# A change to a kernel

A Trainium2 kernel in raw Bass. Each change is traced through the code before it is run; then its result is given, and at the end why.

## The inputs

The reference program's inputs, by name, type and shape:

~~~text
x: float32 [3125, 96]
src: int32 [100000]
dst: int32 [100000]
edge_attr_16: float32 [100000, 16]
L0_gnn_bias1: float32 [96]
L0_gnn_bias2: float32 [96]
L0_gnn_gamma: float32 [96]
L0_gnn_beta: float32 [96]
L1_gnn_W_self1: float32 [96, 96]
L1_gnn_W_neigh1: float32 [96, 96]
L1_gnn_b1: float32 [96]
L1_gnn_W_self2: float32 [96, 96]
L1_gnn_W_neigh2: float32 [96, 96]
L1_gnn_b2: float32 [96]
L2_gnn_W1: float32 [96, 96]
L2_gnn_att_src1: float32 [96]
L2_gnn_att_dst1: float32 [96]
L2_gnn_b1: float32 [96]
L2_gnn_W2: float32 [96, 96]
L2_gnn_att_src2: float32 [96]
L2_gnn_att_dst2: float32 [96]
L2_gnn_b2: float32 [96]
L2_gnn_gn_weight: float32 [96]
L2_gnn_gn_bias: float32 [96]
L2_gnn_gn_mean_scale: float32 [96]
~~~

## The kernel

This version passes the check below. Parts that the changes do not touch are left out, as marked.

~~~python
from collections import namedtuple
from contextlib import ExitStack, contextmanager
import concourse.bass as bass
from concourse import mybir
F32, F16 = mybir.dt.float32, mybir.dt.float16
I32 = mybir.dt.int32
ALU = mybir.AluOpType
ACT = mybir.ActivationFunctionType
AX = mybir.AxisListType.X
P = 128
N = 3125
E = 100000
C = 96
# ... lines 14 to 16 left out
G = 5
NG = NT // G
# ... lines 19 to 74 left out
def semaphores(nc, k, phase, names):
    held = namedtuple(phase, names)(*[nc.alloc_semaphore(f"{phase}_{n}") for n in names.split()])
# ... lines 77 to 83 left out
def flat(ap):
    return ap.rearrange("p a b -> p (a b)")
# ... lines 86 to 88 left out
def centre_rows(nc, k, dve, g, centred):
    return dve.tensor_tensor(tiles(k.H, g), tiles(k.X, g), across(group(k.mean0, g)), ALU.subtract).then_inc(centred, 1)
# ... lines 91 to 103 left out
def build_adjacency(nc, k, d, c):
    def sb(name, shape, dt):
        return c.enter_context(nc.sbuf_tensor(name, shape, dt))
    def sem(name):
        k.held.append(nc.alloc_semaphore(name))
# ... lines 109 to 223 left out
    def _(dve):
# ... lines 225 to 269 left out
        def hot(load, q):
# ... lines 271 to 273 left out
            dve.tensor_tensor(hot_row[:, h, :, :].rearrange("p n (a b) -> p n a b", b=2),
# ... lines 275 to 277 left out
                              .to_broadcast([P, QUAD * WT, P // 2, 2]), ALU.is_equal).then_inc(hot_ready, 1)
            for b in range(WT - 1):
                at = first + b * QUAD
                dve.tensor_tensor(hot_codes(h, b).rearrange("p w (a b) -> p w a b", b=2),
# ... lines 282 to 284 left out
                                  .to_broadcast([P, QUAD, WIDE[b] // 2, 2]), ALU.is_equal).then_inc(hot_ready, 1)
# ... lines 286 to 354 left out
    def _(pe):
        n = NS // SLICES
        def keep_busy(times):
            for _ in range(times):
                nc.tensor.matmul(keys_ps[:, 0:NW], bound[:, 0:P], bound[:, :], start=True, stop=True)
# ... lines 360 to 443 left out
    def _(act):
# ... lines 445 to 448 left out
        nc.scalar.activation(dst_scaled, dst, ACT.Copy, scale=HALF * NT).then_inc(scaled_ready, 1)
        act.wait_ge(rows_ready, 1)
        nc.scalar.activation(row_f, row_i, ACT.Copy).then_inc(rows_f_ready, 1)
# ... lines 452 to 484 left out
        for p in range(PAIRS):
# ... lines 486 to 490 left out
            nc.scalar.activation(k.ADJ[:, :, 2 * p * W:2 * (p + 1) * W].rearrange("p t (b o) -> p t b o", o=W),
                                 counts_of(2 * (p % HELD), 2), ACT.Copy, scale=UNIT).then_inc(stored, 1)
# ... lines 493 to 498 left out
        with act.If(again):
            act.sem_inc(g_stored, 1)
            with act.Fori(0, NW) as w:
                act.wait_ge(g_window_done, w + 1)
                nc.scalar.activation(k.ADJ[:, :, bass.ds(w * W, W)].unsqueeze(2),
                                     counts_of(0, 1), ACT.Copy, scale=UNIT).then_inc(g_stored, 1)
# ... lines 505 to 513 left out
BC = C + 1
BIG = 3.0e38
BN_EPS = GN_EPS = 1e-5
def tiles(ap, g, n=G):
    return ap[:, g * n:(g + 1) * n, :] if isinstance(g, int) else ap[:, bass.ds(g * n, n), :]
def group(ap, g):
    return ap[:, g * G:(g + 1) * G]
# ... lines 521 to 526 left out
def pe_aggregate(k, nc, pe, s, y, y_ready, reads, cols, after, drained=None, between=None, delayed=False):
# ... lines 528 to 553 left out
def keep_busy(nc, k, bank, times):
    for _ in range(times):
        nc.tensor.matmul(k.ps[:, bank, 0:P], k.ident_h[:, :], k.ident_h[:, :], start=True, stop=True)
def act_high(nc, k, g, high, y):
    nc.scalar.activation(part(y, 0, g), tiles(k.H, g), ACT.Copy, scale=SCALE).then_inc(high, 1)
def dve_low(nc, k, dve, g, high, y_ready, y):
    dve.wait_ge(high, g + 1)
    nc.vector.scalar_tensor_tensor(out=part(y, 1, g), in0=tiles(k.H, g), scalar=SCALE, in1=part(y, 0, g), op0=ALU.mult,
                                   op1=ALU.subtract).then_inc(y_ready, 1)
# ... lines 563 to 570 left out
def row_variance(nc, k, dve, s, g):
    dve.wait_ge(s.row_moments, G * (g + 1))
    dve.tensor_scalar(group(k.row_dev, g), tiles(k.moments, g)[:, :, 1], LN_EPS, None, ALU.add).then_inc(s.variance, 1)
def row_scales(nc, k, dve, s, g):
    dve.wait_ge(s.deviation, g + 1)
    dve.reciprocal(group(k.row_scale, g), group(k.row_dev, g)).then_inc(s.row_scale, 1)
    dve.wait_ge(s.row_scale, g + 1)
    nc.vector.scalar_tensor_tensor(out=group(k.row_shift, g), in0=tiles(k.moments, g)[:, :, 0], scalar=-1.0,
                                   in1=group(k.row_scale, g), op0=ALU.mult, op1=ALU.mult).then_inc(s.row_shift, 1)
def act_row_deviation(nc, k, act, s, g):
    act.wait_ge(s.variance, g + 1)
    nc.scalar.activation(group(k.row_dev, g), group(k.row_dev, g), ACT.Sqrt).then_inc(s.deviation, 1)
# ... lines 583 to 606 left out
def measure(nc, k, dve, tiles_turned, measured, n):
# ... lines 608 to 610 left out
    dve.bn_stats(k.column_stats[:, n, :], flat(k.ps[0:C, :, :])[:, at:at + nodes]).then_inc(measured, 1)
# ... lines 612 to 614 left out
def convolutions(nc, k, d, c, block):
    s = semaphores(nc, k, "c1", "chain vectors columns centred value high "
                   "y_ready summed emptied in_clipped in_root factor h_ready tiles_turned measured var_h dev_h affine gated back")
    u = semaphores(nc, k, "c2", "value high y_ready summed emptied added biased next_high next_y " + ROW_NAMES)
    w = semaphores(nc, k, "weights", "loads turned copied")
    bias, bias2 = (k.work[:, n * C:(n + 1) * C] for n in range(2))
    gamma, beta, mean, var, less, dev, scale, shift = (k.columns[:, n:n + 1] for n in range(8))
# ... lines 622 to 625 left out
    turned, logits = k.ps[0:C, 3, 256:256 + 2 * C], k.ps[0:C, 3, 256 + 2 * C:260 + 2 * C]
# ... lines 627 to 644 left out
    def _(dve):
# ... lines 646 to 660 left out
        def finish(n, first, end):
            dve.wait_ge(s.in_root, n + 1)
            chain(dve.reciprocal(k.in_norm[:, first:end], k.in_norm[:, first:end]))
            dve.tensor_scalar(k.in_norm[:, first:end], k.in_norm[:, first:end], 1 / (SCALE * UNIT), None, ALU.mult).then_inc(s.factor, 1)
            dve.wait_ge(s.factor, n + 1)
# ... lines 666 to 670 left out
        for j in range(NT):
# ... lines 672 to 674 left out
            add_parts(nc, k, tiles(k.H, j, 1), j % G).then_inc(s.emptied, 1)
# ... lines 676 to 692 left out
        dve.wait_ge(w.turned, 4)
        for n in range(2):
            dve.tensor_copy(k.att_weights[n][:, 0:C], turned[:, n * C:(n + 1) * C]).then_inc(w.copied, 1)
# ... lines 696 to 699 left out
        nc.vector.scalar_tensor_tensor(out=shift, in0=less, scalar=scale, in1=beta, op0=ALU.mult, op1=ALU.add).then_inc(s.affine, 1)
        for g in range(NG):
            dve.wait_ge(s.back, g + 1)
            dve.tensor_tensor(tiles(k.H, g), back(g), across(group(k.out_norm, g)), ALU.mult).then_inc(u.value, 1)
# ... lines 704 to 712 left out
        for j in range(NT + 6):
            if j < NT:
                dve.wait_ge(u.summed, j + 1)
                add_parts(nc, k, tiles(k.H, j, 1), j % G).then_inc(u.emptied, 1)
# ... lines 717 to 735 left out
        for n, (first, end) in enumerate(zip((0, *FINISHED), FINISHED)):
# ... lines 737 to 763 left out
    def _(pe):
# ... lines 765 to 772 left out
        pe.wait_ge(s.high, 1)
# ... lines 774 to 779 left out
        for n in range(2):
            nc.tensor.transpose(turned[:, n * C:(n + 1) * C], w_in[:, n, :], k.ident[0:C, 0:C]).then_inc(w.turned, 1)
            nc.tensor.matmul(logits[:, 2 * n:2 * n + 2], w_in[:, n, :], a_in[:, n, :], start=True, stop=True).then_inc(w.turned, 1)
# ... lines 783 to 798 left out
def sage(nc, k, d, c, block):
    names = "high summed emptied agg_ready turned copied product added "
    s = semaphores(nc, k, "sg1", names + "chain inputs parts_ready total_ready bound bound_root weights relu biased")
    u = semaphores(nc, k, "sg2", names + "y_ready stored x_stored adj_stored " + ROW_NAMES)
# ... lines 803 to 811 left out
    b1_column, parts, size = work(C, 1), work(C, 2), work(P, 4)
    k.residual_stored, k.x_stored, k.adj_stored, k.h_ready, k.x_added = u.stored, u.x_stored, u.adj_stored, u.normal, u.added
    TURNED, PRODUCT = 5, 6
    @block.sync
    def _(sp):
# ... lines 817 to 822 left out
        for g in range(NG):
            sp.dma_start(d.kept_adj[g * G * P:(g + 1) * G * P, :].rearrange("(t p) q -> p t q", p=P), tiles(k.ADJ, g)).then_inc(u.adj_stored, 16)
        for g in range(NG):
            sp.wait_ge(u.normal, G * (g + 1))
            sp.dma_start(tiles(d.residual, g), tiles(k.H, g)).then_inc(u.stored, 16)
            if g == NG - 2:
                sp.wait_ge(u.added, NT)
                sp.dma_start(d.kept_x, k.X).then_inc(u.x_stored, 16)
        sp.wait_ge(s.inputs, 7 * 16)
    @block.vector
    def _(dve):
# ... lines 834 to 836 left out
        chain(dve.tensor_reduce(parts[:, 0:1], w_squares, axis=AX, op=ALU.add))
# ... lines 838 to 840 left out
        def weights():
            dve.wait_ge(s.total_ready, 1)
            dve.tensor_scalar(size[:, 0:1], k.ps[:, PRODUCT, 0:1], 2.0, 1e-30, ALU.mult, ALU.add).then_inc(s.bound, 1)
            dve.wait_ge(s.bound_root, 1)
            chain(dve.reciprocal(size[:, 2:3], size[:, 1:2]))
            chain(dve.tensor_scalar(b1[:, :], b1[:, :], size[:, 2:3], None, ALU.mult))
            dve.tensor_scalar(w1[:, :], w1[:, :], size[0:C, 2:3], None, ALU.mult).then_inc(s.weights, 1)
            dve.tensor_scalar(w2[:, :], w2[:, :], size[0:C, 1:2], None, ALU.mult).then_inc(s.weights, 1)
        def mean_of(j, v):
            out = A[:, j % 3, :]
            dve.wait_ge(v.summed, j + 1)
            if j >= 3:
                dve.wait_ge(v.turned, j - 2)
# ... lines 854 to 856 left out
        def output_1(j):
            dve.wait_ge(s.product, j + 1)
            dve.tensor_tensor(k.H[:, j, :], k.ps[:, PRODUCT + j % 2, 0:C], b1[:, :], ALU.add).then_inc(s.added, 1)
        weights()
        for j in range(NT + 2):
# ... lines 862 to 865 left out
            if BIASED_FROM <= j < BIASED_FROM + NG:
# ... lines 867 to 869 left out
                dve.tensor_tensor(tiles(k.X, g), tiles(k.X, g), down(b2[:, :], G), ALU.add).then_inc(s.biased, 1)
            if j >= 2 * G and j % G == 0:
                dve_low(nc, k, dve, j // G - 2, s.high, u.y_ready, k.Y)
        dve_low(nc, k, dve, NG - 1, s.high, u.y_ready, k.Y)
# ... lines 874 to 891 left out
    def _(act):
        act.wait_ge(s.bound, 1)
        nc.scalar.activation(size[:, 1:2], size[:, 0:1], ACT.Sqrt).then_inc(s.bound_root, 1)
        def copy_turned(j, v):
            act.wait_ge(v.turned, j + 1)
            if j >= 2:
                act.wait_ge(v.product, j - 1)
            nc.scalar.activation(HT[:, j % 2, :], k.ps[0:C, TURNED, 0:2 * P], ACT.Copy).then_inc(v.copied, 1)
        def relu(g):
            act.wait_ge(s.added, G * (g + 1))
            nc.scalar.activation(tiles(k.H, g), tiles(k.H, g), ACT.Relu).then_inc(s.relu, 1)
            act.wait_ge(s.relu, g + 1)
            act_high(nc, k, g, s.high, k.Y)
# ... lines 905 to 918 left out
    def _(pe):
        def turn(j, v):
# ... lines 921 to 924 left out
            nc.tensor.transpose(k.ps[0:C, TURNED, P:2 * P], k.H[:, j, :], k.ident[:, :]).then_inc(v.turned, 1)
# ... lines 926 to 946 left out
        first, second = step(s, w1), step(u, w2)
# ... lines 948 to 952 left out
def load_destinations(k, d, sp, ch, done):
    sp.dma_start(k.spare[:, ch % 2 * G * P:(ch % 2 + 1) * G * P].rearrange("p (t q) -> p t q", q=P),
                 d.a_dst[ch * G:(ch + 1) * G, :].unsqueeze(0).to_broadcast([P, G, P])).then_inc(done, 16)
def prepare_attention(nc, k, d, c, block, name, layer):
    first = layer == 0
    s = semaphores(nc, k, name, "chain turned copied leaked product emptied_d emptied_a exp_ready t_ready high_ready low_ready "
                   "sized ad_turned ad_copied ad_stored row_0 row_1 extremes ex_turned ex_diag ex_rows looped diagonal_kept")
# ... lines 960 to 966 stand in the diff
        HT += [flat(k.H[0:C, :, :])[:, G * BC + a * G * P:G * BC + (a + 1) * G * P] for a in range(2)]
# ... lines 968 to 976 stand in the diff
        return k.ps[:, 4 + g % 2, 0:G * (C + 2)].rearrange("p (t f) -> p t f", f=C + 2)
    @block.sync
    def _(sp):
        if first:
# ... lines 981 to 988 left out
        for ch in range(2):
            load_destinations(k, d, sp, ch, k.row_ready[ch])
        if first:
            sp.wait_ge(k.residual_stored, NG * 16)
            sp.wait_ge(s.diagonal_kept, 2 * 16)
    @block.vector
    def _(dve):
        chain = Chain(dve, s.chain)
        def evict(g):
# ... lines 998 to 1021 stand in the diff
            for from_tile, end, blocks in diagonal(k, 0, NT):
                dve.tensor_tensor(blocks, blocks, k.loops_h[:, :].unsqueeze(1).to_broadcast([P, end - from_tile, P]),
                                  ALU.add).then_inc(s.looped, 1)
        def leaky(g):
            dve.wait_ge(s.copied, g + 1)
            h = HT[g % len(HT)]
            nc.vector.scalar_tensor_tensor(out=h, in0=h, scalar=0.01, in1=h, op0=ALU.mult, op1=ALU.max).then_inc(s.leaked, 1)
        if not first:
            for g in range(len(HT)):
# ... lines 1031 to 1040 stand in the diff
        dve.wait_ge(s.emptied_d, NG)
        chain.later(dve.tensor_scalar(k.s3[:, :], k.a_s[:, :], -1.0, None, ALU.mult))
        chain(dve.tensor_scalar(k.s2[:, :], k.a_d[:, :], -1.0, None, ALU.mult))
        chain.later(dve.tensor_tensor(k.s2[:, :], k.s2[:, :], k.a_d[:, :], ALU.max))
        chain.later(dve.tensor_reduce(ext[:, 0:1], k.a_s[:, :], axis=AX, op=ALU.max))
        chain.later(dve.tensor_reduce(ext[:, 1:2], k.s3[:, :], axis=AX, op=ALU.max))
        largest(dve, NG - 1)
        dve.wait_ge(s.sized, NG)
# ... lines 1049 to 1066 stand in the diff
            act.preload_act_table(ACT.Exp)
        def factor(g):
            act.wait_ge(s.emptied_d, g + 1)
            for a, scale in ((0, 1.0), (1, SLOPE)):
                nc.scalar.activation(group(factors[a], g), group(k.a_s, g), ACT.Exp, scale=scale).then_inc(s.exp_ready, 1)
# ... lines 1072 to 1083 stand in the diff
                                            function, scale=scale, bias=shift)
            return last
        if not first:
            act.wait_ge(k.affine, 1)
            for g in range(len(HT)):
                normalised(g, HT[g], ACT.Identity, k.scale, k.shift).then_inc(s.copied, 1)
            act.preload_act_table(ACT.Exp)
        for g in range(NG):
            if first:
                act.wait_ge(s.turned, g + 1)
                if g >= 2:
                    act.wait_ge(s.product, g - 1)
                nc.scalar.activation(HT[g % 2], turned_banks(g), ACT.Copy).then_inc(s.copied, 1)
            elif g == 1:
                act.wait_ge(s.product, 1)
                normalised(NG - 1, HT[0], ACT.Identity, k.scale, k.shift).then_inc(s.copied, 1)
            if g >= 1:
# ... lines 1101 to 1114 stand in the diff
            pe.wait_ge(k.h_ready, G * (g + 1))
            if g >= 2:
                pe.wait_ge(s.copied, g - 1)
            for t in range(G):
                last = nc.tensor.transpose(turned_banks(g)[:, t * P:(t + 1) * P], k.H[:, g * G + t, :], k.ident[:, :])
            last.then_inc(s.turned, 1)
        def multiply(g):
            pe.wait_ge(s.copied if first else s.leaked, g + 1)
            if g >= 2:
                pe.wait_ge(s.emptied_d, g - 1)
                pe.wait_ge(s.emptied_a, g - 1)
# ... lines 1126 to 1129 left out
        def busy_until(bank, *events):
            for event, count, times in events:
                pe.wait_ge(event, count)
                keep_busy(nc, k, bank, times)
        for g in range(NG + 1):
# ... lines 1135 to 1138 left out
            if g >= 1:
                multiply(g - 1)
                if first:
                    keep_busy(nc, k, 7, 6)
# ... lines 1143 to 1158 left out
FEATURE_SCALE = 8.0
# ... lines 1160 to 1163 left out
OWN, UNBRANCHED = 4, 2
# ... lines 1165 to 1172 left out
def load_back(k, d, sp):
    for g in range(NG):
        sp.dma_start(tiles(k.R, g), tiles(d.residual, g)).then_inc(k.r_back, 16)
    for g in range(NG):
        sp.dma_start(tiles(k.X, g), tiles(d.kept_x, g)).then_inc(k.x_back, 16)
def diagonal(k, first, end):
    adj = flat(k.ADJ[:, :, :])
    full = min(end, NT - 1)
    most = adj[:, first * (NP + P):full * (NP + P)].rearrange("p (t q) -> p t q", q=NP + P)[:, :, 0:P]
    return [(first, full, most)] + ([(full, NT, adj[:, full * (NP + P):NT * NP].unsqueeze(1))] if end == NT else [])
# ... lines 1183 to 1188 left out
    for first, end, blocks in diagonal(k, m * G, (m + 1) * G):
# ... lines 1190 to 1192 left out
def turn_chunk(k, d, sp, m, first=0, end=NG):
# ... lines 1194 to 1196 left out
def attend(nc, k, d, name, b, last=False, passed=()):
    with ExitStack() as c:
        t = semaphores(nc, k, name, "chain exact_max over_ready under_ready used bank_done first_out both_out z_ready sum_ready "
                       "h_written row_0 row_1 exact_larger step_ready vectors tiles_turned measured")
        exact_names = "chain max_ready max_turned uv_ready diag_ready rows_ready exp_ready prob_ready used out_copied out_turned small h_written larger"
        s = namedtuple(name + "_exact", exact_names)(*t[0:len(exact_names.split())])
        own = c.enter_context(nc.sbuf_tensor(f"{name}_masks", [P, OWN * SLOT], F32))
# ... lines 1204 to 1206 left out
        vectors = c.enter_context(nc.sbuf_tensor(f"{name}_vectors", [P, 3 * CHUNK + G], F32))
        peak, u, v = (vectors[:, n * CHUNK:(n + 1) * CHUNK] for n in range(3))
        rz = vectors[:, 3 * CHUNK:]
        block = c.enter_context(nc.Block())
# ... lines 1211 to 1215 left out
        def exact_vector(dve):
# ... lines 1217 to 1233 left out
            def shifts(ch, n):
                dve.wait_ge(s.max_turned, ch + 1)
                ad, pk, uu, vv = k.a_d[:, nodes(ch, n)], peak[:, 0:n], u[:, 0:n], v[:, 0:n]
                chain(dve.tensor_reduce(pk, k.ps[:, TURN, 0:n * P].rearrange("p (b q) -> p b q", q=P), axis=AX, op=ALU.max))
# ... lines 1238 to 1240 left out
                chain(dve.tensor_tensor(uu, ad, pk, ALU.subtract))
                nc.vector.scalar_tensor_tensor(out=vv, in0=ad, scalar=SLOPE, in1=pk, op0=ALU.mult,
                                               op1=ALU.subtract).then_inc(s.uv_ready, 1)
            def larger(ch, i, e, n):
                dve.wait_ge(s.exp_ready, ch * NT + (i + 1))
# ... lines 1246 to 1260 left out
            def write(ch, n):
# ... lines 1262 to 1264 left out
                out = k.H[:, nodes(ch, n), :]
                dve.tensor_tensor(out, sums[:, :, 0:C], rz[:, 0:n].unsqueeze(2).to_broadcast([P, n, C]), ALU.mult).then_inc(s.h_written, 1)
# ... lines 1267 to 1270 left out
            chain(dve.memset(k.Hg[:, :, C:C + 1], 1.0))
# ... lines 1272 to 1275 left out
            chain(nc.vector.scalar_tensor_tensor(out=k.unscale[:, 1:2], in0=ext[:, 7:8], scalar=-1.0, in1=ext[:, 17:18],
                                                 op0=ALU.mult, op1=ALU.subtract))
# ... lines 1278 to 1294 left out
        def exact_gpsimd(pool):
            for row_in in k.row_ready:
                pool.wait_ge(row_in, 16)
            def diagonals(ch, n):
                pool.wait_ge(s.uv_ready, ch + 1)
                for a, of in ((0, u), (1, v)):
                    pool.tensor_tensor(diag[:, a, 0:n * P].rearrange("p (b q) -> p b q", q=P),
                                       k.ident[:, :].unsqueeze(1).to_broadcast([P, n, P]),
                                       of[:, 0:n].unsqueeze(2).to_broadcast([P, n, P]), ALU.mult).then_inc(s.diag_ready, 1)
            with pool.Fori(0, CHUNKS) as ch:
                diagonals(ch, CHUNK)
        def exact_scalar(act):
            def exponentials(ch, n):
                act.wait_ge(s.rows_ready, ch + 1)
                for i in range(NT):
# ... lines 1310 to 1313 left out
                    nc.scalar.activation(exp_v[:, e, 0:n * P], k.ps[:, ROWS_V, 0:n * P], ACT.Exp,
                                         bias=k.a_s5[:, i:i + 1]).then_inc(s.exp_ready, 1)
                act.wait_ge(s.used, (ch + 1) * NT + 2)
                nc.scalar.activation(out_sb[0:C + 1, 0:n * P], k.ps[0:C + 1, OUT, 0:n * P], ACT.Copy).then_inc(s.out_copied, 1)
            with act.Fori(0, CHUNKS) as ch:
                exponentials(ch, CHUNK)
        def exact_tensor(pe):
# ... lines 1321 to 1336 left out
            def products(ch, n):
                for i in range(NT):
                    pe.wait_ge(s.prob_ready, ch * NT + (i + 1))
                    nc.tensor.matmul(k.ps[0:C + 1, OUT, 0:n * P], k.Hg[:, i, 0:C + 1], prob[:, i % 2, 0:n * P],
                                     start=i == 0, stop=i == NT - 1).then_inc(s.used, 1)
            def chunk(ch, n):
                turn_maxima(ch, n)
                rows(ch, n)
                products(ch, n)
# ... lines 1346 to 1351 left out
        features = (k.G1, k.G2)
        dead, free_h = flat(k.Hg), flat(k.H[:, :, :])
        row = [k.spare[:, n * WIDTH:(n + 1) * WIDTH] for n in range(2)]
        parts = dead[:, SLOT:SLOT + G * 2 * BC].rearrange("p (t f) -> p t f", f=2 * BC)
        steps = NG * NT
        units = []
        for ch in range(NG):
            sizes = [1] * SINGLES[ch] + [MOST_TILES] * ((NT - SINGLES[ch]) // MOST_TILES)
            units += [(ch, sum(sizes[:n]), size) for n, size in enumerate(sizes)]
        unit_at = [u for u, (ch, first, n) in enumerate(units) for i in range(n)]
        def end_of(u):
            ch, first, n = units[u]
            return ch * NT + first + n
        def mask_slots():
            slots = [(own[:, SLOT * n:SLOT * (n + 1)], NG) for n in range(OWN)]
# ... lines 1367 to 1370 left out
            for u in range(len(units)):
                m = min((m for m in range(len(slots)) if units[u][0] < slots[m][1]), key=lambda m: held_to[m])
                given.append((slots[m][0], held_to[m]))
                held_to[m] = end_of(u)
            return given
        over_slots = mask_slots()
        def step_of(x):
            at = (x - (end_of(unit_at[x]) - units[unit_at[x]][2])) * MASK
            return over_slots[unit_at[x]][0][:, at:at + MASK].bitcast(mybir.dt.bfloat16)
        def masks(u, dt):
            return over_slots[u][0][:, 0:units[u][2] * MASK].bitcast(dt).rearrange("p (n q) -> p n q", q=WIDTH)
        def over_of(x):
            return masks(unit_at[x], F16)[:, x - end_of(unit_at[x]) + units[unit_at[x]][2], :]
# ... lines 1384 to 1388 left out
        def counts_of(u):
            ch, first, n = units[u]
# ... lines 1391 to 1410 left out
        def small_vector(dve):
            def over(u):
                ch, first, n = units[u]
                dve.wait_ge(t.step_ready, end_of(u))
# ... lines 1415 to 1417 left out
            def under(u):
                dve.wait_ge(t.over_ready, u + 1)
                dve.tensor_tensor(counts_of(u), counts_of(u), masks(u, F16), ALU.subtract).then_inc(t.under_ready, 1)
            def add(ch, q):
                j = ch * G + q
                dve.wait_ge(t.first_out, j + 1)
                dve.tensor_tensor(parts[:, q, :], parts[:, q, :], bank_of(j)[:, 2 * BC:4 * BC], ALU.add).then_inc(t.both_out, 1)
            def write(ch):
                out = tiles(k.H, ch)
                dve.wait_ge(t.both_out, (ch + 1) * G)
                dve.tensor_tensor(parts[:, :, 0:BC], parts[:, :, 0:BC], parts[:, :, BC:2 * BC], ALU.add).then_inc(t.sum_ready, 1)
# ... lines 1429 to 1431 left out
                dve.tensor_tensor(out, parts[:, :, 0:C], rz[:, 0:G].unsqueeze(2).to_broadcast([P, G, C]), ALU.mult).then_inc(t.h_written, 1)
            over(0)
            for u, (ch, first, n) in enumerate(units):
# ... lines 1435 to 1439 left out
                if u + 1 < len(units):
# ... lines 1441 to 1455 left out
        def step(act, x):
            ch, i = divmod(x, NT)
            if i == 0:
                act.wait_ge(k.row_ready[ch] if ch < 2 else (t.row_0, t.row_1)[ch % 2], 16 * max(ch // 2, 1))
# ... lines 1460 to 1465 stand in the diff
                j = ch * G + q
                if ch and q == 0:
                    act.wait_ge(t.h_written, ch)
                if q < G - 1:
# ... lines 1470 to 1472 left out
                nc.scalar.activation(parts[:, q, :], bank_of(j)[:, 0:2 * BC], ACT.Copy, scale=k.in_norm[:, j:j + 1]).then_inc(t.first_out, 1)
# ... lines 1474 to 1482 left out
        def small_tensor(pe):
            def product(ch, i, q):
# ... lines 1485 to 1487 left out
                nc.tensor.matmul(bank[:, 0:2 * BC], over_of(x)[:, q * P:(q + 1) * P], features[0][:, i, :], start=i == 0, stop=False)
                return nc.tensor.matmul(bank[:, 2 * BC:4 * BC], under_of(x)[:, q * P:(q + 1) * P], features[1][:, i, :], start=False,
                                        stop=i == NT - 1)
            def use(ch, i, blocks):
# ... lines 1492 to 1494 left out
                for q in blocks:
                    j = ch * G + q
                    if i == 0 and j >= BANKS:
                        pe.wait_ge(t.both_out, j + 1 - BANKS)
                    end = product(ch, i, q)
                    if q == G - 1:
# ... lines 1501 to 1507 stand in the diff
                        use(ch, i, blocks)
                end = NT - (BEHIND if ch < NG - 1 else BEHIND_LAST)
                for i in range(AHEAD, end):
                    use(ch, i, range(G))
# ... lines 1512 to 1524 left out
        def _(sp):
# ... lines 1526 to 1535 left out
                    for m in range(NG - 1):
                        sp.sem_inc(k.adj_first, 16)
                        sp.sem_inc(k.adj_back[m], 16 * reloads(m))
            with sp.Else():
                small_sync(sp)
# ... lines 1541 to 1549 stand in the diff
        @block.gpsimd
        def _(pool):
            if passed:
                nc.clear_and_free_semaphores(passed)
            wide = pool.value_load(k.wide[0:1, 0:1], min_val=0, max_val=1)
            with pool.If(wide):
                pool.wait_ge(t.step_ready, UNBRANCHED)
# ... lines 1557 to 1562 stand in the diff
            with act.If(wide):
                exact_scalar(act)
            with act.Else():
                small_scalar(act)
# ... lines 1567 to 1573 left out
def graph_norm(nc, k, d, c, block, name):
    s = semaphores(nc, k, name, "chain var_h dev_h affine")
    mean, var, offset, unit, scale, shift, dev, less = (k.columns[:, n:n + 1] for n in range(4, 12))
    k.affine, k.scale, k.shift = s.affine, scale, shift
    @block.vector
    def _(dve):
# ... lines 1580 to 1589 left out
        chain(dve.reciprocal(scale, dev))
        chain(dve.tensor_tensor(scale, scale, k.norm_weight, ALU.mult))
        nc.vector.scalar_tensor_tensor(out=shift, in0=offset, scalar=scale, in1=k.norm_beta, op0=ALU.mult,
# ... lines 1593 to 1600 left out
def last_norm(nc, k, d, c, block):
    s = semaphores(nc, k, "last", "scaled raised lifted bent added measured row_moments variance deviation row_scale row_factor row_shift "
                   "normal high y_ready unscaled summed emptied final stored")
    R = k.R
    held = flat(k.H[:, :, :])
    turned = [held[0:C, g * G * P:(g + 1) * G * P] for g in range(3)] + [k.spare[0:C, g * G * P:(g + 1) * G * P] for g in range(2)]
# ... lines 1607 to 1614 left out
    def _(dve):
        def lift(g):
            dve.wait_ge(s.raised, g + 1)
            dve.wait_ge(k.r_back, 16 * NG)
            dve.tensor_tensor(flat(tiles(R, g)), raised(g), flat(tiles(R, g)), ALU.add).then_inc(s.lifted, 1)
        def bend(g):
            dve.wait_ge(s.lifted, g + 1)
            nc.vector.scalar_tensor_tensor(out=tiles(R, g), in0=tiles(R, g), scalar=LEAK, in1=tiles(R, g),
                                           op0=ALU.mult, op1=ALU.max).then_inc(s.bent, 1)
        def add(g):
            dve.wait_ge(s.bent, g + 1)
            dve.wait_ge(k.x_back, 16 * NG)
            dve.tensor_tensor(tiles(k.X, g), tiles(k.X, g), tiles(R, g), ALU.add).then_inc(s.added, 1)
# ... lines 1628 to 1638 left out
        def scales(g):
            dve.wait_ge(s.deviation, g + 1)
            dve.reciprocal(group(k.row_dev, g), group(k.row_dev, g)).then_inc(s.row_factor, 1)
            dve.wait_ge(s.row_factor, g + 1)
            dve.tensor_tensor(group(k.row_scale, g), group(k.row_dev, g), group(k.dis, g), ALU.mult).then_inc(s.row_scale, 1)
            dve.wait_ge(s.row_scale, g + 1)
            nc.vector.scalar_tensor_tensor(out=group(k.row_shift, g), in0=tiles(k.moments, g)[:, :, 0], scalar=-1.0,
                                           in1=group(k.row_scale, g), op0=ALU.mult, op1=ALU.mult).then_inc(s.row_shift, 1)
        def low(g):
            dve.wait_ge(s.high, g + 1)
            nc.vector.scalar_tensor_tensor(out=part(k.Y, 1, g), in0=tiles(R, g), scalar=SCALE, in1=part(k.Y, 0, g), op0=ALU.mult,
                                           op1=ALU.subtract).then_inc(s.y_ready, 1)
# ... lines 1651 to 1655 left out
        for g in range(NG):
# ... lines 1657 to 1660 left out
            if g >= 1:
                low(g - 1)
# ... lines 1663 to 1667 left out
        low(NG - 1)
        dve.tensor_scalar(k.inv_deg[:, :], k.dis[:, :], 1 / (SCALE * UNIT), None, ALU.mult).then_inc(s.unscaled, 1)
        dve.wait_ge(s.unscaled, 1)
        def final(j):
            dve.wait_ge(s.emptied, j + 1)
            nc.vector.scalar_tensor_tensor(out=k.X[:, j, :], in0=k.H[:, j, :], scalar=k.inv_deg[:, j:j + 1], in1=k.X[:, j, :],
                                           op0=ALU.mult, op1=ALU.add).then_inc(s.final, 1)
        for j in range(NT):
            dve.wait_ge(s.summed, j // 2 + 1)
            nc.vector.tensor_reduce(tiles(k.H, j, 1), sums(j).rearrange("p (q f) -> p f q", q=PARTS), axis=AX,
# ... lines 1678 to 1682 left out
    def _(act):
        def scaled(g):
            for t, a, z in turned_spans(g * G, (g + 1) * G):
                last = nc.scalar.activation(turned[g][:, (t - g * G) * P:(t - g * G) * P + z - a], flat(k.ps[0:C, :, :])[:, a:z],
                                            ACT.Identity, scale=k.scale, bias=k.shift)
            last.then_inc(s.scaled, 1)
        def rows(g):
            act.wait_ge(s.row_shift, g + 1)
            for t in range(g * G, (g + 1) * G):
                nc.scalar.activation(R[:, t, :], k.X[:, t, :], ACT.Relu, scale=k.row_scale[:, t:t + 1],
                                     bias=k.row_shift[:, t:t + 1]).then_inc(s.normal, 1)
            act.wait_ge(s.normal, G * (g + 1))
            nc.scalar.activation(part(k.Y, 0, g), tiles(R, g), ACT.Copy, scale=SCALE).then_inc(s.high, 1)
        act.wait_ge(k.affine, 1)
        for g in range(NG):
            scaled(g)
# ... lines 1699 to 1702 left out
    def _(pe):
        def keep_busy(at, times):
            for _ in range(times):
                nc.tensor.matmul(at, k.ident_h[:, :], k.ident_h[:, :], start=True, stop=True)
        def raise_rows(g):
            if g >= 4:
                pe.wait_ge(s.lifted, g - 3)
            pe.wait_ge(s.scaled, g + 1)
            for t in range(G):
                last = nc.tensor.transpose(raised(g)[:, t * C:(t + 1) * C], turned[g][:, t * P:(t + 1) * P], k.ident[0:C, 0:C])
# ... lines 1713 to 1726 left out
        keep_busy(raised(0)[:, 0:P], FILL)
        for g in range(NG):
            raise_rows(g)
        for step, count, times in ((s.added, 1, 10), (s.measured, G, 14), (s.row_moments, G, 16), (s.row_shift, 1, 10)):
            pe.wait_ge(step, count)
            keep_busy(sums(0)[:, 0:P], times)
        for t in range(G):
            pe.wait_ge(s.normal, t + 1)
            keep_busy(sums(0)[:, 0:P], 5)
        pe.wait_ge(s.high, 1)
        keep_busy(sums(0)[:, 0:P], 8)
# ... lines 1738 to 1753 left out
        for first, end in zip((0, *ENDS), ENDS):
# ... lines 1755 to 1761 left out
def network(nc, d):
    with ExitStack() as c:
        def sb(name, shape, dt):
            return c.enter_context(nc.sbuf_tensor(name, shape, dt))
        k = OnChip()
        k.held = []
        k.ADJ = sb("adjacency", [P, NT, NP], F16)
        x_memory = sb("x_sb", [P, NT * BC], F32)
        k.X = x_memory[:, 0:NT * C].rearrange("p (t f) -> p t f", f=C)
        k.G1 = x_memory[:, :].bitcast(F16).rearrange("p (t f) -> p t f", f=2 * BC)
        k.ident, k.ident_h, k.loops_h = sb("ident", [P, P], F32), sb("ident_h", [P, P], F16), sb("loops_h", [P, P], F16)
        k.ones, k.ones_h = sb("ones", [P, P], F32), sb("ones_h", [P, 2], F16)
        k.out_deg, k.mean0, k.var0 = (sb(n, [P, NT], F32) for n in ("out_deg", "mean0", "var0"))
        k.clipped, k.roots = sb("clipped", [P, 2, NT], F32), sb("roots", [P, 2, NT], F32)
        k.out_norm = k.roots[:, 0, :]
        k.H = sb("h_sb", [P, NT, C], F32)
        with ExitStack() as c2:
            build_adjacency(nc, k, d, c2)
        built, k.held = k.held, []
        k.loose = sb("loose", [P, NT * BC], F32)
        k.R = k.loose[:, 0:NT * C].rearrange("p (t f) -> p t f", f=C)
        k.G2 = k.loose[:, :].bitcast(F16).rearrange("p (t f) -> p t f", f=2 * BC)
        k.x_memory = x_memory
        y32 = sb("y_sb", [P, NT * (C + 2) + 2 * G * P + 2 * C], F32)[:, :]
        k.Y = y32[:, 0:NT * YC // 2].bitcast(F16).rearrange("p (t f) -> p t f", f=YC)
        k.T = y32[:, 0:NT * C].rearrange("p (t f) -> p t f", f=C)
        k.Hg = y32[:, 0:NT * (C + 2)].rearrange("p (t f) -> p t f", f=C + 2)
        k.spare = y32[:, NT * (C + 2):]
        k.T2 = y32[:, NT * YC // 2:NT * YC // 2 + 2 * G * C].rearrange("p (a t f) -> p a t f", a=2, f=C)
        scalars = sb("node_scalars", [P, 11, NT], F32)
# ... lines 1792 to 1797 left out
            scalars[:, n, :] for n in range(11))
        k.columns = k.s3[0:C, 0:12]
        k.mscale, k.gat_bias, k.norm_weight, k.norm_beta = (k.columns[:, n:n + 1] for n in range(4))
        k.column_stats = scalars[0:C, 0:2, :].rearrange("p a b -> p (a b)")[:, 0:6 * (NC + 1)].rearrange("p (n e) -> p n e", e=6)
# ... lines 1802 to 1807 stand in the diff
            convolutions(nc, k, d, c, block)
            sage(nc, k, d, c, block)
            prepare_attention(nc, k, d, c, block, "prep1", 0)
# ... lines 1811 to 1817 stand in the diff
            graph_norm(nc, k, d, c, block, "norm1")
            prepare_attention(nc, k, d, c, block, "prep2", 1)
        k.adj_turned = semaphores(nc, k, "adj", " ".join(f"turned_{m}" for m in range(NG)))
        k.r_back, k.x_back = semaphores(nc, k, "back", "r x")
# ... lines 1822 to 1855 left out
~~~

## The check

Each version is built for the chip and then run in the instruction-level simulator with its race detector on. The run must end, and the outputs must be finite and agree with the reference within bounds. A version can fail by a data race, a semaphore race, a deadlock, NaN or inf, wrong values, a read of memory that it has not written, or a refusal by the build. The simulator fills memory that was never written with NaN and refuses most reads of bytes that still belong to an earlier tile.

## Change 1, to the kernel above

~~~diff
--- before.py
+++ after.py
@@ -960,7 +960,7 @@
     weights = k.att_weights[layer]
     ext = k.ext
     size = c.enter_context(nc.sbuf_tensor(f"{name}_size", [P, NG], F32))
-    scratch = [c.enter_context(nc.sbuf_tensor(f"{name}_scaled", [P, G * BC], F32))[:, :], flat(k.H[:, :, :])[:, 0:G * BC]]
+    scratch = [k.scaled, flat(k.H[:, :, :])[:, 0:G * BC]]
     scratch = [a.rearrange("p (t f) -> p t f", f=BC) for a in scratch]
     HT = [k.spare[0:C, a * G * P:(a + 1) * G * P] for a in range(2)]
     if not first:
@@ -968,9 +968,35 @@
     factors, features = (k.s1, k.a_unit), (k.G1, k.G2)
     k.row_ready = s.row_0, s.row_1
     def largest(dve, g):
+        source = tiles(k.Hg, g) if g < NG - 1 else products(g)
+        if g < NG - 1:
+            dve.wait_ge(s.emptied_a, g + 1)
+        dve.tensor_reduce(size[:, g:g + 1], source[:, :, 0:C], axis=mybir.AxisListType.XY, op=ALU.max,
+                          apply_absolute_value=True).then_inc(s.sized, 1)
+    def scaled(dve, g):
         dve.wait_ge(s.emptied_a, g + 1)
-        dve.tensor_reduce(size[:, g:g + 1], tiles(k.Hg, g)[:, :, 0:C], axis=mybir.AxisListType.XY, op=ALU.max,
-                          apply_absolute_value=True).then_inc(s.sized, 1)
+        dve.wait_ge(s.exp_ready, 2 * (g + 1))
+        if g == 0 and first:
+            dve.wait_ge(k.residual_stored, NG * 16)
+        if g == 0 and first:
+            dve.wait_ge(s.turned, 2)
+        for a in range(2):
+            if g:
+                dve.wait_ge(s.low_ready, 2 * (g - 1) + a + 1)
+            dve.tensor_tensor(scratch[a], tiles(k.Hg, g)[:, :, 0:BC], group(factors[a], g).unsqueeze(2).to_broadcast([P, G, BC]),
+                              ALU.mult).then_inc(s.t_ready, 1)
+    def low(dve, g):
+        for a in range(2):
+            dve.wait_ge(s.high_ready, 2 * g + a + 1)
+            into = tiles(features[a], g)
+            nc.vector.scalar_tensor_tensor(out=into[:, :, BC:2 * BC], in0=scratch[a], scalar=FEATURE_SCALE, in1=into[:, :, 0:BC],
+                                           op0=ALU.mult, op1=ALU.subtract).then_inc(s.low_ready, 1)
+    def high(act, g):
+        if g == 0 and first:
+            act.wait_ge(k.x_stored, 16)
+        for a in range(2):
+            act.wait_ge(s.t_ready, 2 * g + a + 1)
+            nc.scalar.activation(tiles(features[a], g)[:, :, 0:BC], scratch[a], ACT.Copy, scale=FEATURE_SCALE).then_inc(s.high_ready, 1)
     def turned_banks(g):
         return flat(k.ps[0:C, g % 2 * 2:g % 2 * 2 + 2, :])[:, 0:G * P]
     def products(g):
@@ -998,24 +1024,6 @@
             dve.wait_ge(s.product, g + 1)
             dve.tensor_copy(group(k.a_d, g), products(g)[:, :, C + 1])
             dve.tensor_copy(group(k.a_s, g), products(g)[:, :, C]).then_inc(s.emptied_d, 1)
-        def scaled(g):
-            dve.wait_ge(s.emptied_a, g + 1)
-            dve.wait_ge(s.exp_ready, 2 * (g + 1))
-            if g == 0 and first:
-                dve.wait_ge(k.residual_stored, NG * 16)
-            if g == 0 and first:
-                dve.wait_ge(s.turned, 2)
-            for a in range(2):
-                if g:
-                    dve.wait_ge(s.low_ready, 2 * (g - 1) + a + 1)
-                dve.tensor_tensor(scratch[a], tiles(k.Hg, g)[:, :, 0:BC], group(factors[a], g).unsqueeze(2).to_broadcast([P, G, BC]),
-                                  ALU.mult).then_inc(s.t_ready, 1)
-        def low(g):
-            for a in range(2):
-                dve.wait_ge(s.high_ready, 2 * g + a + 1)
-                into = tiles(features[a], g)
-                nc.vector.scalar_tensor_tensor(out=into[:, :, BC:2 * BC], in0=scratch[a], scalar=FEATURE_SCALE, in1=into[:, :, 0:BC],
-                                               op0=ALU.mult, op1=ALU.subtract).then_inc(s.low_ready, 1)
         chain(dve.memset(k.Hg[:, :, C:C + 1], 1.0))
         if first:
             dve.wait_ge(k.adj_stored, NG * 16)
@@ -1031,10 +1039,11 @@
                 leaky(g)
         for g in range(NG):
             evict(g)
-            if g >= 2:
-                low(g - 2)
+            if 2 <= g < NG - 1:
+                low(dve, g - 2)
+            if 1 <= g < NG - 1:
+                scaled(dve, g - 1)
             if g >= 1:
-                scaled(g - 1)
                 largest(dve, g - 1)
             if g == 0 and not first:
                 leaky(NG - 1)
@@ -1049,18 +1058,26 @@
         chain.later(dve.tensor_reduce(ext[:, 3:4], size[:, :], axis=AX, op=ALU.max))
         chain(dve.tensor_reduce(ext[:, 2:3], k.s2[:, :], axis=AX, op=ALU.max))
         dve.tensor_scalar(ext[:, 3:4], ext[:, 3:4], SMALL / LARGEST, None, ALU.mult).then_inc(s.extremes, 1)
-        low(NG - 2)
-        scaled(NG - 1)
+        low(dve, NG - 3)
         chain.later(dve.tensor_scalar(k.a_s5[:, :], k.a_s[:, :], STEEP, None, ALU.mult))
         dve.wait_ge(s.ex_turned, 1)
         chain(dve.tensor_reduce(ext[0:4, 4:5], k.ps[0:4, 6, 0:P], axis=AX, op=ALU.max))
         dve.tensor_scalar(ext[0:4, 5:9], k.ident[0:4, 0:4], ext[0:4, 4:5], None, ALU.mult).then_inc(s.ex_diag, 1)
-        low(NG - 1)
+        scaled(dve, NG - 2)
         dve.wait_ge(s.ex_rows, 1)
         chain.later(dve.tensor_copy(ext[:, 16:18], k.ps[:, 7, 0:2]))
         chain.later(dve.tensor_scalar(ext[0:1, 9:10], k.ps[0:1, 7, 3:4], SMALL / LARGEST * SMALLEST, BIG, ALU.is_lt, ALU.mult))
         chain(dve.tensor_reduce(ext[0:1, 0:1], k.ps[0:1, 7, 0:4], axis=AX, op=ALU.max))
         chain(dve.tensor_scalar(k.wide[0:1, 0:1], ext[0:1, 0:1], ext[0:1, 9:10], SMALL, ALU.max, ALU.is_gt))
+    def last_features(dve):
+        low(dve, NG - 2)
+        scaled(dve, NG - 1)
+        low(dve, NG - 1)
+    def last_highs(act):
+        high(act, NG - 2)
+        high(act, NG - 1)
+    k.last_features, k.last_highs, k.low_ready = last_features, last_highs, s.low_ready
+    k.late = s.emptied_a, s.exp_ready, s.t_ready, s.high_ready, s.low_ready
     @block.scalar
     def _(act):
         if first:
@@ -1072,12 +1089,6 @@
         def empty(g):
             act.wait_ge(s.product, g + 1)
             nc.scalar.activation(tiles(k.Hg, g)[:, :, 0:C], products(g)[:, :, 0:C], ACT.Copy).then_inc(s.emptied_a, 1)
-        def high(g):
-            if g == 0 and first:
-                act.wait_ge(k.x_stored, 16)
-            for a in range(2):
-                act.wait_ge(s.t_ready, 2 * g + a + 1)
-                nc.scalar.activation(tiles(features[a], g)[:, :, 0:BC], scratch[a], ACT.Copy, scale=FEATURE_SCALE).then_inc(s.high_ready, 1)
         def normalised(g, out, function, scale, shift):
             for t, a, z in turned_spans(g * G, (g + 1) * G):
                 last = nc.scalar.activation(out[:, (t - g * G) * P:(t - g * G) * P + z - a], flat(k.ps[0:C, :, :])[:, a:z],
@@ -1101,14 +1112,13 @@
                 factor(g - 1)
                 empty(g - 1)
             if g >= 2:
-                high(g - 2)
-        factor(NG - 1)
-        empty(NG - 1)
+                high(act, g - 2)
         act.wait_ge(s.ad_turned, 1)
         nc.scalar.activation(HT[0][0:NT, 0:P], k.ps[0:NT, 2, 0:P], ACT.Copy).then_inc(s.ad_copied, 1)
+        act.wait_ge(s.sized, NG)
+        empty(NG - 1)
+        factor(NG - 1)
         nc.scalar.activation(k.in_norm[:, :], k.a_d[:, :], ACT.Exp, scale=1 - SLOPE).then_inc(s.exp_ready, 1)
-        high(NG - 2)
-        high(NG - 1)
     @block.tensor
     def _(pe):
         def turn(g):
@@ -1460,6 +1470,8 @@
             u = unit_at[x]
             if over_slots[u][1] and x == end_of(u) - units[u][2]:
                 act.wait_ge(t.used, over_slots[u][1])
+            elif u >= OWN and x == end_of(u) - units[u][2]:
+                act.wait_ge(k.low_ready, 2 * NG)
             nc.scalar.activation(step_of(x), row[ch % 2], ACT.Relu, bias=k.a_s5[:, i:i + 1], scale=STEEP).then_inc(t.step_ready, 1)
         def small_scalar(act):
             def first_out(ch, q):
@@ -1501,7 +1513,8 @@
                         end.then_inc(t.used, 1)
                     elif i == NT - 1:
                         end.then_inc(t.bank_done, 1)
-            keep_busy(nc, k, 1, 22)
+            keep_busy(nc, k, 1, 32)
+            pe.wait_ge(k.low_ready, 2 * NG)
             for ch in range(NG):
                 for blocks in (EARLY, range(len(EARLY), G)):
                     for i in range(AHEAD):
@@ -1541,9 +1554,11 @@
             sp.wait_ge(t.vectors, 4 * 16)
         @block.vector
         def _(dve):
+            k.last_features(dve)
             wide = dve.value_load(k.wide[0:1, 0:1], min_val=0, max_val=1)
             with dve.If(wide):
                 dve.wait_ge(t.step_ready, UNBRANCHED)
+                dve.wait_ge(k.low_ready, 2 * NG)
                 exact_vector(dve)
             with dve.Else():
                 small_vector(dve)
@@ -1557,6 +1572,7 @@
                 exact_gpsimd(pool)
         @block.scalar
         def _(act):
+            k.last_highs(act)
             for x in range(UNBRANCHED):
                 step(act, x)
             wide = act.value_load(k.wide[0:1, 0:1], min_val=0, max_val=1)
@@ -1802,6 +1818,7 @@
         k.unscale = sb("unscale", [P, 2], F32)
         k.ext = sb("extremes", [P, 18], F32)
         k.wide = sb("wide", [1, 1], I32)
+        k.scaled = sb("scaled", [P, G * BC], F32)[:, :]
         k.att_weights_2 = sb("att_weights_2", [C, C + 2], F32)[:, :]
         k.ps = c.enter_context(nc.psum_tensor("banks", [P, 8, 512], F32))
         with phases(nc) as (c, block):
@@ -1811,7 +1828,7 @@
             @block.gpsimd
             def _(pool):
                 nc.clear_and_free_semaphores(built)
-        passed = [s for s in k.held if s not in k.row_ready]
+        passed = [s for s in k.held if s not in (*k.row_ready, *k.late)]
         k.adj_first, *k.adj_back = semaphores(nc, k, "reload", "first " + " ".join(f"back_{m}" for m in range(NG)))
         attend(nc, k, d, "gat1", d.gat_b1, False, passed)
         with phases(nc) as (c, block):
~~~

### Trace

1. Hunks in order.
 - `scratch[0]` moves from a phase tensor to `k.scaled`.
 - `largest` reads PSUM `products(4)` for the last group. `scaled`, `low` and `high` become outer functions taking the engine.
 - The DVE loop and tail are rescheduled: low 2 and scaled 3 stay in the tail. `last_features` and `last_highs` are exported, as are `k.low_ready` and the five semaphores in `k.late`.
 - The ACT tail copies `ad` first, then waits `sized`, then runs `empty(4)`, `factor(4)` and the `in_norm` exponential.
 - `attend`: ACT `step` gains a `low_ready` wait, PE gains ten keep-busy matmuls and a `low_ready` wait, and DVE and ACT begin with the exported work.
 - `network`: `k.scaled` is 485 F32, and `passed` excludes `k.late`.

2. Group order on DVE, with NG = 5 (NT = 25, G = 5). The loop bodies give:
 - g=1: `scaled(0)`, `largest(0)`
 - g=2: `low(0)`, `scaled(1)`, `largest(1)`
 - g=3: `low(1)`, `scaled(2)`, `largest(2)`
 - g=4: `largest(3)` only
 The tail gives `largest(4)`, `low(2)`, `scaled(3)`. `last_features` gives `low(3)`, `scaled(4)`, `low(4)`. Every low g falls between scaled g and scaled g+1, so a scratch buffer is never overwritten before its low. The completion of that low is also waited for: `dve.wait_ge(s.low_ready, 2 * (g - 1) + a + 1)`; for g=4, a=1 the count is 8, exactly the increments of groups 0 to 3.

3. ACT order: `high(0)`, `high(1)`, `high(2)` at g = 2, 3, 4, then `high(3)` and `high(4)` in `last_highs`. `high(2)` waits `t_ready` 5 and 6, which `scaled(2)` gives at DVE g=3. That needs `emptied_a` 3 and `exp_ready` 6, produced at ACT g=3 before `high(1)`. `low(1)` at DVE g=3 needs `high_ready` 4 from ACT g=3, whose `factor(2)` needs only `emptied_d` 3. At ACT g=4, `factor(3)` needs `emptied_d` 4, from `evict(3)`, which precedes `low(1)`. No cycle appears.

4. Could the ACT tail block? It waits `ad_turned`, whose PE producer is in left-out lines. It then waits `sized` 5. DVE reaches `largest(4)` after `largest(3)`, which waits `emptied_a` 4, given by `empty(3)` inside the ACT loop. `largest(4)` skips the `emptied_a` wait, so it does not depend on `empty(4)`. DVE's later `scaled(3)` needs `emptied_a` 4 and `exp_ready` 8, both produced in the loop. The waits close without a loop. Any `busy_until` arguments on PE naming the delayed semaphores are left out and cannot be judged.

5. PSUM bank 4: `products(4)` is `k.ps[:, 4, 0:490]`. Does DVE's new read collide with ACT's `empty(4)`? The Trainium skill's PSUM page says that even two reads by different engines of one bank and quadrant collide. `act.wait_ge(s.sized, NG)` puts `empty(4)` after the fifth reduction completes, and the `evict(4)` copies are earlier on DVE, with `dve.wait_ge(s.emptied_d, NG)` between. PE's last write there is `multiply(4)`, which `evict(4)` awaited through `product` 5. The visible PE fillers use bank 7, ACT's `ad` copy reads bank 2, and `empty(3)` reads bank 5. The reduction has one PSUM input over [128, 5, 96], which VectorE may read. Its values equal what `empty` would copy, so `size` is unchanged.

6. Dropping `factor(4)` from before the `ad` copy: did its `emptied_d` 5 wait protect `HT[0]`, which `multiply(4)` reads? The copy itself waits `ad_turned`; the tensor engine page states that matmuls complete in program order, so a transpose of `a_d` placed after `multiply(4)` implies its reads ended. `a_d` cannot be complete before `evict(4)`, which itself needs that product. The exact wait on PE is left out.

7. Do the deferred semaphores survive? In `attend`, GpSimd runs `nc.clear_and_free_semaphores(passed)` beside the other engines. The deferred work uses `high_ready` and `low_ready` (low), `emptied_a`, `exp_ready`, `low_ready` and `t_ready` (scaled), and `t_ready` and `high_ready` (high). The `residual_stored`, `turned` and `x_stored` waits are under `g == 0`, and the deferred groups are 3 and 4. `k.late` lists all five names. `s.sized` is cleared but its waits are all in the preparing phase. The second `attend` call is left out; its default is `passed=()`.

8. Final counts: `low_ready` gets two per group, 10 in all, which equals `2 * NG` in every new wait. `prep2` makes fresh semaphores and replaces `k.low_ready` before a later `attend` is traced.

9. Memory live across the phase boundary. `size` is a phase tensor, but neither deferred function touches it. Scratch 0 is persistent now, and `scratch[1]` is `k.H[:, 0:485]`. The inputs are `Hg` words 1470 to 2449 and `factors`, with writes into `G1` and `G2`. Who in `attend` touches these early?
 - Masks: `slots` starts with four `own` slots, and `min` over `held_to` takes the first of equals, so with equal starting values units 0 to 3 sit in `own`. Slots over `dead` and `free_h` are first used at unit 4 or later, with second element 0, so the `elif` waits `low_ready` 10 first. A reused slot waits `t.used`, which PE raises only after its own `low_ready` wait. Construction lines 1367 to 1370 are left out.
 - `parts` lies in `dead`. ACT writes it in `first_out` after PE's products, which follow `pe.wait_ge(k.low_ready, 2 * NG)`.
 - PE reads `features` only after that wait. Its keep-busy matmuls read `ident_h` and write bank 1, which the deferred work does not use.
 - `k.H` is written by DVE's `write`, downstream of those products.
 - `row` in `k.spare` lies beyond `Hg`.
 In the wide branch DVE waits `low_ready` before `exact_vector`; the shown ACT and GpSimd work hangs on `rows_ready` and `uv_ready`, which follow DVE.

10. Deadlock in `attend`? ACT runs `last_highs` before any `step`, and DVE runs `last_features` before its branch. `low(3)` needs `high(3)`, whose `t_ready` 8 came from `scaled(3)`. `scaled(4)` needs `low_ready` 8, and `high(4)` needs `t_ready` 10. GpSimd and DVE then wait `step_ready` 2, given by steps 0 and 1, which use `own`. All are reachable.

11. Space: `k.scaled` adds 1940 bytes outside the preparing phases and nothing inside them. SLOT and several tensors are left out, so no total can be formed. The ISA shapes of the moved instructions are unchanged.

12. Weighing: no fault stands in the printed lines. The riskiest access is ACT's mask write into `H` while DVE still reads group 4 there; `act.wait_ge(k.low_ready, 2 * NG)` closes it, and bank 4 is closed by the `sized` wait. Residual risk lies in unseen PE waits, slot construction and space. The forecast is that the version passes.

Verdict before the run: it passes the check (chance of passing: 80 in 100).

### Result

The version passed the check. It also gave the right result on a Trainium2 chip.

## Why change 1 passed

A near version failed with a data race:

~~~text
PsumBankConflict: PSUM bank conflict (core 0): Activation READ(banks) and the earlier DVE READ(banks) both use PSUM bank 4, partitions 0-31, and nothing orders them: the earlier instruction is DVE instruction #828 and engine Activation is only synchronized with DVE instructions through #827.
Prior Instruction I-9683 : DVE TensorReduce out=[dt.float32@prep1_size_set:[[5, 128], [1, 1]]] in=[dt.float32@banks_set+2048:[[4096, 128], [98, 5], [1, 96]]] op=AluOpType.max axis=AxisListType.XY apply_absolute_value=True  update:S[prep1_sized]++1
[cut]
~~~

From that version to this one (the hunks that bear on the fault; one other is left out):

~~~diff
--- before.py
+++ after.py
@@ -968,4 +968,10 @@
     factors, features = (k.s1, k.a_unit), (k.G1, k.G2)
     k.row_ready = s.row_0, s.row_1
+    def largest(dve, g):
+        source = tiles(k.Hg, g) if g < NG - 1 else products(g)
+        if g < NG - 1:
+            dve.wait_ge(s.emptied_a, g + 1)
+        dve.tensor_reduce(size[:, g:g + 1], source[:, :, 0:C], axis=mybir.AxisListType.XY, op=ALU.max,
+                          apply_absolute_value=True).then_inc(s.sized, 1)
     def scaled(dve, g):
         dve.wait_ge(s.emptied_a, g + 1)
@@ -1019,6 +1025,4 @@
             dve.tensor_copy(group(k.a_d, g), products(g)[:, :, C + 1])
             dve.tensor_copy(group(k.a_s, g), products(g)[:, :, C]).then_inc(s.emptied_d, 1)
-            dve.tensor_reduce(size[:, g:g + 1], products(g)[:, :, 0:C], axis=mybir.AxisListType.XY, op=ALU.max,
-                              apply_absolute_value=True).then_inc(s.sized, 1)
         chain(dve.memset(k.Hg[:, :, C:C + 1], 1.0))
         if first:
@@ -1040,4 +1044,6 @@
             if 1 <= g < NG - 1:
                 scaled(dve, g - 1)
+            if g >= 1:
+                largest(dve, g - 1)
             if g == 0 and not first:
                 leaky(NG - 1)
@@ -1048,4 +1054,5 @@
         chain.later(dve.tensor_reduce(ext[:, 0:1], k.a_s[:, :], axis=AX, op=ALU.max))
         chain.later(dve.tensor_reduce(ext[:, 1:2], k.s3[:, :], axis=AX, op=ALU.max))
+        largest(dve, NG - 1)
         dve.wait_ge(s.sized, NG)
         chain.later(dve.tensor_reduce(ext[:, 3:4], size[:, :], axis=AX, op=ALU.max))
@@ -1109,4 +1116,5 @@
         act.wait_ge(s.ad_turned, 1)
         nc.scalar.activation(HT[0][0:NT, 0:P], k.ps[0:NT, 2, 0:P], ACT.Copy).then_inc(s.ad_copied, 1)
+        act.wait_ge(s.sized, NG)
         empty(NG - 1)
         factor(NG - 1)
~~~

The easiest place to break is PSUM bank 4, read by DVE's `largest` and ACT's `empty`. For groups 0 to 3 `source` is `tiles(k.Hg, g)`, so the reduction reads SBUF, after `dve.wait_ge(s.emptied_a, g + 1)`. For group 4 it still reads `products(4)`, bank 4, but ACT's `act.wait_ge(s.sized, NG)` stands before `empty(NG - 1)`, and the fifth increment of `sized` comes from that reduction.

The near version reduced `products(g)` in every `evict`, after the copy that increments `emptied_d`, and ACT had no wait on `sized`. Its message names the DVE TensorReduce at `banks_set+2048` (bank 4) as instruction #828, with ACT ordered only through #827. #827 is likely the `a_s` copy and the ACT read likely `empty`; the message names neither. The reduction is group 0's, because its output `prep1_size_set` carries no offset and so is column 0 of `size`. For groups 0 to 3 `factor` precedes `empty`, so ACT waits for `emptied_d` and not for the reduction behind it.

The rule comes from the message and the PSUM skill page alike: two engines on one bank and quadrant need an order, even when both only read. The deferred work is held by `low_ready` 10 and by keeping `k.late` out of `passed`.

The trace in hindsight. The forecast was right. Step 5 decided it: it found the group 4 read of bank 4 and closed it with the `sized` wait. The pair that the near run reports is group 0's, which is removed by reducing `tiles(k.Hg, g)` for groups 0 to 3; step 4 gave the `emptied_a` order for `largest(4)`'s predecessors.

Step 1 is false where it says "low 2 and scaled 3 stay in the tail": in the old loop `low(g - 2)` and `scaled(g - 1)` at g = 4 gave `low(2)` and `scaled(3)`, so this change moves both into the tail. Step 9 gives the deferred work's `Hg` input as words 1470 to 2449, which is too wide: `scaled(3)` runs in the preparing phase, so only `scaled(4)` reads `Hg` later, within words 1960 to 2449. The verdict does not depend on either.

Steps 4 and 6 left PE waits open, step 9 the slot list, step 11 the space; all rested on left-out lines. The pass settles these for the simulator, and the chip gave the right result.

To carry over. When a reduction on one engine is moved onto a PSUM bank that another engine also reads, check that what orders the two engines covers the reduction itself, as a wait on its own increment does here, and not only the instruction issued before it.
